# A change to a kernel

A Trainium2 kernel in raw Bass for eight cores. Each change is traced through the code before it is run; then its result is given, and at the end why.

## The inputs

From the reference program:

~~~python
kernel_name = 'mk_vit_tower_cls_d1_tok_img4096_r4_7762e8'
~~~

The reference program's inputs, by name, type and shape, before any split over the cores:

~~~text
x: float32 [32, 128, 64, 2]
cls_tok: float32 [1, 1, 1024]
L0_tok_log_dt: float32 [128, 2]
L0_tok_Lambda: float32 [64, 2]
L0_attn_wq: float32 [1024, 1024]
L0_attn_wk: float32 [256, 1024]
L0_attn_wv: float32 [256, 1024]
L0_attn_wo: float32 [1024, 1024]
L0_ffn_bases: int8 [4, 1024, 1024]
L0_ffn_alphas: float32 [4, 1024, 1]
~~~

## The kernel

This version passes the check below. Parts that the changes do not touch are left out, as marked.

~~~python
import math
from contextlib import ExitStack
import numpy as np
import concourse.bass as bass
from concourse import mybir
F32 = mybir.dt.float32
F32R = mybir.dt.float32r
BF16 = mybir.dt.bfloat16
ALU = mybir.AluOpType
ACT = mybir.ActivationFunctionType
AX = mybir.AxisListType
P = 128
NCORES = 8
BATCH = 32
NB = BATCH // NCORES
T = 128
H = T
D = 1024
NS = 64
IC = D // P
HD = 32
GROUPS = 4
KVW = 256
ROWS = NB * T
NA, NC, ND = 16, 8, 8
NBT = NC * ND
EPS_TOK = 1e-7
EPS_LN = 1e-5
TWO_PI = 2.0 * math.pi
MAGIC = 1.5 * 2.0**23
TURN = 6.283185
NEG = -1.0e30
SCALE = 1.0 / math.sqrt(HD)
K = 4
OB = P // K
NPARTS = 3
PW = 256
# ... lines 38 to 40 left out
HC = 8
STEPS = H // HC
XK = 3
QUARTER = STEPS // 4
CW = 32
def host_constants(core):
    top = np.arange(P) < NS
# ... lines 48 to 58 stand in the diff
    c["mask"] = np.where(k <= q, 0.0, NEG).astype(np.float32)
    inv = 1.0 / 10000.0 ** (np.arange(0, HD, 2, dtype=np.float32) / HD)
    f = np.arange(T + 1, dtype=np.float32)[:, None] * inv[None, :].astype(np.float32)
    emb = np.concatenate([f, f], axis=-1)[1:]
    cos, sin = np.cos(emb).T, np.sin(emb).T
# ... lines 64 to 66 left out
def need(engine, semaphore, value):
    if value > 0:
        engine.wait_ge(semaphore, value)
def quarter_columns(t, blocks, quarter):
    return t[:, blocks, :].rearrange("p i (b q h) -> p i b q h", b=NB, q=4)[:, :, :, quarter, :]
def load_rows(sp, mem, io, steps, dst, loaded):
    for k in range(XK):
        sp.wait_ge(mem["tok_stored"][k], 16 * len(range(k, steps.stop, XK)))
    first, count = steps.start % QUARTER * HC * NB, len(steps) * HC * NB
    src = io["x_tok"][steps.start * HC:steps.stop * HC].rearrange("h b n -> (h b) n")
    sp.dma_start(dst[first:first + count, :], src).then_inc(loaded, 16)
def prelude(nc, mem, io):
    CHUNKS = D // P
# ... lines 80 to 136 stand in the diff
        alpha_part = sb("alpha_part", [P, NBLK, NPARTS], BF16)
        delta = sb("p_delta", [P, OB])
        deltab = sb("p_deltab", [P, OB], BF16)
        pick = sb("pick", [P, NBLK * NPARTS, OB], BF16)
# ... lines 141 to 180 stand in the diff
        u_ready = sem("p_u_ready")
        multiplied = sem("p_multiplied")
        evicted = sem("p_evicted")
        tok_stored = mem["tok_stored"]
        rows_loaded = [sem(f"p_rows_loaded{i}") for i in range(2)]
        half_ready = sem("p_half_ready")
# ... lines 187 to 193 stand in the diff
        low_ready = sem("p_low_ready")
        block = ctx.enter_context(nc.Block())
        def tile_parts(t, half):
            i = slice(4 * half, 4 * half + 4)
# ... lines 198 to 212 stand in the diff
                    eshift[:, e0:e0 + ne].unsqueeze(1).broadcast_to([P, H, ne]))
        cut = lambda t, i, n: grid(t[:, i * HC * n:(i + 1) * HC * n], n)
        def b_product(C, Dd, i):
            return (cut(C, i, NC).unsqueeze(3).broadcast_to([P, HC, NC, ND]),
                    cut(Dd, i, ND).unsqueeze(2).broadcast_to([P, HC, NC, ND]))
        def g_product(U, A, i):
            return (cut(U, i, NB).unsqueeze(3).broadcast_to([P, HC, NB, NA]),
                    cut(A, i, NA).unsqueeze(2).broadcast_to([P, HC, NB, NA]))
        b_view = lambda t: t.rearrange("p (h c d) -> p h c d", h=HC, c=NC)
        g_view = lambda t: t.rearrange("p (h c a) -> p h c a", h=HC, c=NB)
# ... lines 223 to 232 stand in the diff
            for half in range(2):
                there, here = slice(NS * half, NS * half + NS), slice(NS * (1 - half), NS * (1 - half) + NS)
                sp.dma_start(w2[there], io["W"][here]).then_inc(w_loaded, 16)
            def store_weights(p):
                sp.wait_ge(wf_copied, 2 * p + 2)
                sp.dma_start(io["wf"][p], wfs[p % 2][:]).then_inc(wf_stored[p % 2], 16)
            store_weights(0)
            store_weights(1)
            for name in ("ident", "mask", "rope"):
# ... lines 242 to 248 stand in the diff
                    sp.wait_ge(wf_stored[q % 2], 32)
                    load_rows(sp, mem, io, steps, rows[q + 1], rows_loaded[q])
                else:
                    sp.wait_ge(turned, 2)
# ... lines 253 to 260 stand in the diff
                    n = PANEL_AFTER.index(i)
                    sp.dma_start(mem["stage"][n][:], io["panels"][n]).then_inc(mem["panel_loaded"][n], 16)
# ... lines 263 to 329 stand in the diff
                             mem["w1"][:, 0].rearrange("p i n -> p (i n)").bitcast(F32),
# ... lines 331 to 396 stand in the diff
                    for half in range(2):
                        act.wait_ge(turned, 2 * t + half + 1)
                        high, _, source = tile_parts(t, half)
                        nc.scalar.activation(high, source, ACT.Copy).then_inc(high_ready, 1)
# ... lines 401 to 406 stand in the diff
        def _(dve):
            n = [0]
            def link(ins):
                n[0] += 1
# ... lines 411 to 499 stand in the diff
                    high, low, source = tile_parts(t, half)
                    V.tensor_tensor(low, source, high.bitcast(F32), ALU.subtract).then_inc(low_ready, 1)
            for i in range(STEPS):
                if i == LOW_AFTER:
# ... lines 504 to 518 stand in the diff
                            ALU.subtract).then_inc(mem["split_low"], 1)
# ... lines 520 to 555 stand in the diff
                        wide = r.stop
                        for k in range(4):
                            c = (4 * half + k) * P
                            last = nc.tensor.transpose(pX[half][:, k * wide:(k + 1) * wide], rows[t][r, c:c + P],
                                                       mem["ident"][r, 0:wide])
                        last.then_inc(turned, 1)
UNIT = [(0, 0), (1, 0), (0, 1), (1, 1)] + [(b, kb) for b in range(2, NB) for kb in range(2)]
UNITS = len(UNIT)
KEY_PARTS = (slice(0, 2), slice(2, 4))
CLS = NB
VECTOR_SPLITS = range(F_PANEL - 1)
STATS = {"ns": "n", "ms": "m"}
# ... lines 568 to 608 left out
    last = UNITS - 1
# ... lines 610 to 618 left out
    bank, before, latest, turn = {}, {}, {}, 0
# ... lines 620 to 636 left out
def transformer(nc, mem, io):
# ... lines 638 to 650 left out
    with ExitStack() as ctx:
        sb = lambda n, s, d=F32: ctx.enter_context(nc.sbuf_tensor(n, s, d))
        sem = lambda n: ctx.enter_context(nc.semaphore(n))
# ... lines 654 to 659 left out
        xc = mem["xc"]
# ... lines 661 to 667 left out
        rstd = [sb(f"rstd{i}", [P, 1]) for i in range(2)]
        minus_half = mem["minus_half"]
        with ExitStack() as early:
            QT = early.enter_context(nc.sbuf_tensor("QT", [P, IC, ROWS], F32))
# ... lines 672 to 676 left out
        V = sb("V", [P, NB, KVW // HD, VE])
# ... lines 678 to 683 left out
        top = [sb(f"top{i}", [P, 16]) for i in range(2)]
# ... lines 685 to 691 left out
        pS = [ctx.enter_context(nc.psum_tensor(f"pS{j}", [P, 4 * T], F32)) for j in range(2)]
        pT = [ctx.enter_context(nc.psum_tensor(f"pT{j}", [P, 4 * T], F32)) for j in range(2)]
# ... lines 694 to 699 left out
        var_ready = sem("var_ready")
        rstd_ready = sem("rstd_ready")
# ... lines 702 to 862 left out
        def _(dve):
            V_ = nc.vector
            n = [0]
            def link(ins):
                n[0] += 1
                ins.then_inc(chain, 1)
                dve.wait_ge(chain, n[0])
# ... lines 870 to 907 left out
            for step in SEQ:
# ... lines 909 to 958 left out
                elif number is not None:
# ... lines 960 to 982 left out
                    else:
# ... lines 984 to 986 left out
                        V_.tensor_tensor(res, bank[0:CW, 0:width], res, ALU.add).then_inc(item_taken, 1)
        @block.tensor
        def _(pe):
# ... lines 990 to 996 left out
            X = (th, tl)
            C = (ch, cl)
            def key_part(block, quarters):
                W = (wh[place_of(K_PANEL)], wl[place_of(K_PANEL)])
# ... lines 1001 to 1004 left out
            def item(step):
# ... lines 1006 to 1010 left out
                if panel is not None:
                    pe.wait_ge(split_low, panel + 1)
                    W = (wh[place_of(panel)], wl[place_of(panel)])
# ... lines 1014 to 1057 left out
                last.then_inc(item_ready, 1)
            for step in SEQ:
# ... lines 1060 to 1065 left out
                elif kind == "sc":
# ... lines 1067 to 1075 left out
                    last.then_inc(scored, 1)
                elif kind == "t":
# ... lines 1078 to 1083 left out
                    last.then_inc(pt_ready, 1)
                elif kind == "pv":
# ... lines 1086 to 1094 left out
                    last.then_inc(pv_done, 1)
def build(nc, io):
    with ExitStack() as ctx:
        io["x_tok"] = nc.dram_tensor("x_tok", [H, NB, D], F32, kind="Internal").ap()
        io["wf"] = nc.dram_tensor("wf", [D // PW, P, IC, PW], F32, kind="Internal").ap()
        mem = {"stage": [ctx.enter_context(nc.sbuf_tensor(f"stage{i}", [P, IC * PW], F32)) for i in range(2)],
               "panel_loaded": [ctx.enter_context(nc.semaphore(f"panel_loaded{i}")) for i in range(2)]}
        for name, shape in (("xc", [P, D]), ("ident", [P, P]), ("mask", [P, T]), ("rope", [P, 2 * T]), ("minus_half", [P, 1])):
            mem[name] = ctx.enter_context(nc.sbuf_tensor(name, shape, F32))
        with ExitStack() as early:
            mem["mag"] = early.enter_context(nc.sbuf_tensor("mag", [P, 2 * IC * PW], F32))
# ... lines 1106 to 1109 left out
        mem["last_tokens"] = ctx.enter_context(nc.sbuf_tensor("last_tokens", [P, HC * NBT], F32))
        mem["xn"] = [ctx.enter_context(nc.sbuf_tensor(f"xn{i}", [P, D], F32)) for i in range(2)]
        for name in ("const_loaded", "xc_loaded", "split_high", "split_low"):
            mem[name] = ctx.enter_context(nc.semaphore(name))
        mem["tok_stored"] = [ctx.enter_context(nc.semaphore(f"tok_stored{i}")) for i in range(XK)]
        mem["rows_loaded"] = [ctx.enter_context(nc.semaphore(f"rows_loaded{i}")) for i in range(2)]
        prelude(nc, mem, io)
        transformer(nc, mem, io)
def kernel(x, cls_tok, L0_tok_log_dt, L0_tok_Lambda, L0_attn_wq, L0_attn_wk, L0_attn_wv, L0_attn_wo,
# ... lines 1119 to 1121 left out
    lay = np.ascontiguousarray
    f = lambda a: np.asarray(a)
    heads = lambda w: w.reshape(2, 4, GROUPS, HD, -1).transpose(0, 2, 1, 3, 4).reshape(D, -1)
    wq, wk, wv, wo = f(L0_attn_wq), f(L0_attn_wk), f(L0_attn_wv), f(L0_attn_wo)
# ... lines 1126 to 1128 left out
    turn = lambda a, c, axis: np.concatenate(np.split(a, [P * c], axis=axis)[::-1], axis=axis)
    cores = []
    for c in range(NCORES):
        bases = turn(turn(f(L0_ffn_bases), c, 1), c, 2)
        alphas = turn(f(L0_ffn_alphas), c, 1)
# ... lines 1134 to 1146 stand in the diff
    for name, a in cores[0].items():
        io[name] = nc.dram_tensor("in_" + name, a.shape, mybir.dt.from_np(a.dtype), kind="ExternalInput").ap()
    io["out"] = nc.dram_tensor("out_tokens", (NB, T, D), F32, kind="ExternalOutput").ap()
    io["out_cls"] = nc.dram_tensor("out_cls", (CW, P), F32, kind="ExternalOutput").ap()
# ... lines 1151 to 1157 left out
~~~

## The check

Each version is built for the chip and then run in the instruction-level simulator with its race detector on. The run must end, and the outputs must be finite and agree with the reference within bounds. A version can fail by a data race, a semaphore race, a deadlock, NaN or inf, wrong values, a read of memory that it has not written, or a refusal by the build. The simulator fills memory that was never written with NaN and refuses most reads of bytes that still belong to an earlier tile.

## Change 1, to the kernel above

~~~diff
--- before.py
+++ after.py
@@ -48,11 +48,13 @@
     c = {}
     a_first = P // NBT * core
     e = np.concatenate([np.arange(ND), ND * np.arange(NC), NBT * ((np.arange(NA) + a_first) % NA)])
-    c["exps"] = np.tile(e.astype(np.float32), (P, 1))
+    exps = np.tile(e.astype(np.float32), (P, 1))
     half_pi = math.pi / 2
-    upper = [-TURN, half_pi, -TURN, 0, -1, 1, half_pi, 1, -1]
-    lower = [TURN, 0, -TURN, half_pi, 1, -1, half_pi, -1, 1]
-    c["signs"] = np.array([upper if x else lower for x in top], np.float32)
+    root = math.sqrt(EPS_TOK) / 2
+    upper = [-TURN, half_pi, -TURN, 0, -1, 1, half_pi, 1, -1, root, EPS_LN]
+    lower = [TURN, 0, -TURN, half_pi, 1, -1, half_pi, -1, 1, root, EPS_LN]
+    signs = np.array([upper if x else lower for x in top], np.float32)
+    c["small"] = np.concatenate([exps, signs], axis=1)
     c["ident"] = np.eye(P, dtype=np.float32)
     c["delta"] = np.tile(np.eye(OB, dtype=np.float32), (K, 1))
     q, k = np.arange(T)[:, None], np.arange(T)[None, :]
@@ -80,57 +82,60 @@
     PER = P // OB
     NBASE = 4
     DEEP = 3
+    LATE = 6
     START = (0, 2 * QUARTER - 1, 3 * QUARTER - 1)
-    SQUARE, NORM, TURN_ROWS, MEAN, HIGH, RSTD = 1, 2, 4, 4, 5, 5
+    SQUARE, NORM, TURN_ROWS, HIGH, RSTD = 1, 2, 4, 5, 5
     LOW_AFTER = 9
     after = lambda i, lag: [t for t, first in enumerate(START) if min(first + lag, STEPS - 1) == i]
     before = lambda i, lag: [t for t, first in enumerate(START) if min(first + lag, STEPS) == i]
     PANEL_AFTER = (2, 6)
-    VECTOR_B2 = (3, 7, 11)
     SPLIT_AFTER = (6, 10)
+    CHUNK_AFTER = {0: LATE, 2: LATE + 1}
+    STORE_AFTER = 3
     with ExitStack() as ctx:
         sb = lambda n, s, d=F32: ctx.enter_context(nc.sbuf_tensor(n, s, d))
         sem = lambda n: ctx.enter_context(nc.semaphore(n))
+        NE = ND + NC + NA
+        NSMALL = 2 + NE + 11
         logdt = sb("logdt", [P, 2, H])
         dt = sb("dt", [P, 2, H])
-        lam = sb("lam", [P, 2])
-        NE = ND + NC + NA
-        exps = sb("p_exps", [P, NE])
+        small = sb("small", [P, NSMALL])
+        lam, exps, signs = small[:, 0:2], small[:, 2:2 + NE], small[:, 2 + NE:NSMALL]
         eshift = sb("eshift", [P, NE])
-        signs = sb("p_signs", [P, 9])
         g = sb("g", [P, 5])
+        lam2 = sb("lam2", [P, 2])
         a = sb("a", [P, 2, H])
         turns = sb("turns", [P, H])
         z = sb("z", [P, 2, 2, H])
-        SZ = {"Y": 4 * H, "D": H * ND, "C": H * NC, "A": H * NA}
-        OFF = {"Y": 0, "D": 4 * H, "C": 4 * H + H * ND, "A": 4 * H + H * (ND + NC)}
-        PH = sum(SZ.values())
-        phase = sb("phase", [P, PH])
+        SZ = {"D": H * ND, "C": H * NC, "A": H * NA}
+        OFF = {"D": 0, "C": H * ND, "A": H * (ND + NC)}
+        phase = sb("phase", [P, sum(SZ.values())])
+        phase_y = sb("phase_y", [P, 4 * H])
         mag = mem["mag"]
-        D1 = sb("D1", [P, H * ND])
+        D1a = sb("D1a", [P, H * ND])
         C1 = sb("C1", [P, H * NC])
         C2 = sb("C2", [P, H * NC])
         A1 = sb("A1", [P, H * NA])
-        D2 = phase[:, OFF["D"]:OFF["D"] + SZ["D"]]
-        A2 = phase[:, OFF["A"]:OFF["A"] + SZ["A"]]
-        em = sb("em", [P, 2, H])
         early = lambda k, first, n: mem["stage"][k][:, first:first + n]
+        two = lambda t: t.rearrange("p (r h) -> p r h", r=2)
         sin_y = early(1, 0, 4 * H)
-        tmp = [early(1, (4 + 2 * i) * H, 2 * H).rearrange("p (r h) -> p r h", r=2) for i in range(4)]
+        tanh = two(early(1, 4 * H, 2 * H))
+        half2 = two(early(1, 6 * H, 2 * H))
+        tanh2 = early(1, 8 * H, H)
+        root2 = early(1, 9 * H, H)
+        den = early(1, 10 * H, H)
+        inv = early(1, 11 * H, H)
         w1, w2 = early(1, 12 * H, H * NB), early(0, 0, H * NB)
         ut = early(0, H * NB, H * NB)
-        nd_re = sb("nd_re", [P, 2, H])
-        nd_im = sb("nd_im", [P, 2, H])
-        y = sb("y", [P, 2, H])
-        y2 = sb("y2", [P, 3, H])
-        F = sb("F", [P, 2, H])
-        FS = sb("FS", [P, 2, H])
-        U1 = sb("U1", [P, H * NB])
+        m = sb("m", [P, 2, 2, H])
+        cr = sb("cr", [P, 2, H])
+        cp = sb("cp", [P, 2, H])
         U2 = sb("U2", [P, H * NB])
         work = sb("work", [P, 4 * DEEP, HC * NBT])
         B1, B2, G, G2 = ([work[:, DEEP * k + i, :] for i in range(DEEP)] for k in range(4))
         whole = work[:].rearrange("p k n -> p (k n)")
-        xk = [mem["last_tokens"][0:NB * NA, :] if i == (STEPS - 1) % XK else sb(f"xk{i}", [NB * NA, HC * NBT])
+        PAIRS = HC // 2
+        xk = [(mem["last_tokens"] if i == (STEPS - 1) % XK else sb(f"xk{i}", [P, PAIRS * NBT]))[:, 0:PAIRS * NBT]
               for i in range(XK)]
         NBLK = D // OB
         alpha = [sb(f"alpha{i}", [P, NBLK]) for i in range(NPARTS)]
@@ -141,40 +146,57 @@
         base = [t[:].rearrange("p (b n) -> p b n", b=PER) for t in mem["base"]]
         wfs = [sb(f"wfs{i}", [P, IC, PW]) for i in range(2)]
         rows = [mem["xn"][0]] + [wfs[t % 2][:].rearrange("p i n -> p (i n)")[:, 0:D] for t in range(2)]
-        unused = mag[:, IC * PW:IC * PW + D]
+        unused = D1a
         total = sb("p_total", [P, 1])
         mean = sb("p_mean", [P, 1])
+        shift = sb("p_shift", [P, 1])
         squares = sb("p_squares", [P, 1])
         var = sb("p_var", [P, 1])
         rstd = sb("p_rstd", [P, 1])
         bias = sb("p_bias", [P, 1])
         pW = [ctx.enter_context(nc.psum_tensor(f"pW{i}", [P, IC, P], F32)) for i in range(2)]
-        pK = [ctx.enter_context(nc.psum_tensor(f"pK{i}", [P, HC * NBT], F32)) for i in range(2)]
-        pX = [ctx.enter_context(nc.psum_tensor(f"pX{i}", [P, 4 * P], F32)) for i in range(2)]
+        flat = [t[:].rearrange("p i n -> p (i n)") for t in pW]
+        pK = [flat[0][:, 512 * i:512 * i + PAIRS * NBT] for i in range(2)]
+        pX = [flat[1][:, 512 * i:512 * i + 4 * P] for i in range(2)]
+        pD = ctx.enter_context(nc.psum_tensor("pD", [P, H * ND], F32))
+        pU = ctx.enter_context(nc.psum_tensor("pU", [P, 512], F32))
+        pG = ctx.enter_context(nc.psum_tensor("pG", [P, 512], F32))
         loaded = sem("p_loaded")
         alpha_loaded = sem("p_alpha_loaded")
         w_loaded = sem("p_w_loaded")
         base_loaded = [sem(f"p_base_loaded{i}") for i in range(NBASE)]
+        parts_ready = sem("p_parts_ready")
         pick_ready = sem("p_pick_ready")
         wf_ready = sem("p_wf_ready")
         wf_copied = sem("p_wf_copied")
         wf_stored = [sem(f"p_wf_stored{i}") for i in range(2)]
+        small_ready = sem("p_small_ready")
         dt_ready = sem("p_dt_ready")
         a_ready = sem("p_a_ready")
         z_ready = sem("p_z_ready")
         tanh_ready = sem("p_tanh_ready")
+        tanh2_ready = sem("p_tanh2_ready")
         mag_ready = sem("p_mag_ready")
         turns_ready = sem("p_turns_ready")
         a_phase = sem("p_a_phase")
-        phase_ready = sem("p_phase_ready")
-        abs_ready = sem("p_abs_ready")
-        sin_ready = sem("p_sin_ready")
+        a_round = sem("p_a_round")
+        y_phase = sem("p_y_phase")
+        d_phase = sem("p_d_phase")
+        c_phase = sem("p_c_phase")
+        a_reduced = sem("p_a_reduced")
+        y_sin = sem("p_y_sin")
+        half2_ready = sem("p_half2_ready")
+        c_sin = sem("p_c_sin")
+        d_abs = sem("p_d_abs")
+        d_sin = sem("p_d_sin")
+        a_abs = sem("p_a_abs")
+        a_sin = sem("p_a_sin")
+        d1_scaled = sem("p_d1_scaled")
         scaled = sem("p_scaled")
+        a_scaled = sem("p_a_scaled")
         chain = sem("p_vector_chain")
-        pool_chain = sem("p_pool_chain")
         b1_ready = sem("p_b1_ready")
         b2_ready = sem("p_b2_ready")
-        b2_vector = sem("p_b2_vector_ready")
         g1_ready = sem("p_g1_ready")
         g2_ready = sem("p_g2_ready")
         g_ready = sem("p_g_ready")
@@ -187,7 +209,9 @@
         total_ready = sem("p_total_ready")
         mean_ready = sem("p_mean_ready")
         squares_ready = sem("p_squares_ready")
+        var_ready = sem("p_var_ready")
         rstd_ready = sem("p_rstd_ready")
+        bias_ready = sem("p_bias_ready")
         rows_ready = sem("p_rows_ready")
         turned = sem("p_turned")
         high_ready = sem("p_high_ready")
@@ -198,15 +222,16 @@
             if t == 0:
                 return mem["ch"][:, i, :], mem["cl"][:, i, :], pX[half][:, 0:4 * CW].rearrange("p (i c) -> p i c", i=4)
             return (quarter_columns(mem["th"], i, t - 1), quarter_columns(mem["tl"], i, t - 1),
-                    pX[half][:].rearrange("p (i h b) -> p i b h", i=4, b=NB))
+                    pX[half].rearrange("p (i h b) -> p i b h", i=4, b=NB))
         tile_rows = lambda t: slice(0, CW) if t == 0 else slice(0, P)
         grid = lambda v, ne: v.rearrange("p (h e) -> p h e", e=ne)
         E0 = {"D": 0, "C": ND, "A": ND + NC}
         NEXP = {"D": ND, "C": NC, "A": NA}
-        A_CUT = SZ["A"] // 4
-        part = lambda t, n: t[:, OFF[n]:OFF[n] + SZ[n]]
-        MOFF = {n: OFF[n] - SZ["Y"] for n in "DCA"}
-        mpart = lambda n: mag[:, MOFF[n]:MOFF[n] + SZ[n]]
+        part = lambda n: phase[:, OFF[n]:OFF[n] + SZ[n]]
+        mpart = lambda n: mag[:, OFF[n]:OFF[n] + SZ[n]]
+        D2, A2 = part("D"), part("A")
+        A_CUTS = 4
+        a_cut = lambda t, k: t[:, SZ["A"] // A_CUTS * k:SZ["A"] // A_CUTS * (k + 1)]
         def outer(v, n):
             e0, ne = E0[n], NEXP[n]
             return (v.unsqueeze(2).broadcast_to([P, H, ne]),
@@ -223,10 +248,6 @@
         @block.sync
         def _(sp):
             sp.dma_start(logdt[:], io["log_dt"].partition_broadcast(P)).then_inc(loaded, 16)
-            for half in range(2):
-                sp.dma_start(lam[NS * half:NS * half + NS, :], io["Lambda"]).then_inc(loaded, 16)
-            sp.dma_start(exps[:], io["exps"]).then_inc(loaded, 16)
-            sp.dma_start(signs[:], io["signs"]).then_inc(loaded, 16)
             sp.dma_start(alpha[0][:], io["alphas"]).then_inc(alpha_loaded, 16)
             sp.dma_start(delta[:], io["delta"]).then_inc(alpha_loaded, 16)
             sp.dma_start(w1[:], io["W"]).then_inc(w_loaded, 16)
@@ -242,7 +263,6 @@
                 sp.dma_start(mem[name][:], io[name]).then_inc(mem["const_loaded"], 16)
             sp.dma_start(mem["xc"][:], io["cls"].partition_broadcast(P)).then_inc(mem["xc_loaded"], 16)
             store_weights(2)
-            store_weights(3)
             def load_quarter(q):
                 steps = range(QUARTER * q, QUARTER * (q + 1))
                 if q < 2:
@@ -253,8 +273,10 @@
                     load_rows(sp, mem, io, steps if q == 2 else steps[:-1], mem["xn"][q - 2], mem["rows_loaded"][q - 2])
             for i in range(STEPS):
                 sp.wait_ge(evicted, i + 1)
-                dst = io["x_tok"][i * HC:(i + 1) * HC].rearrange("h b (a p) -> (b a) h p", p=NBT)
-                sp.dma_start(dst, xk[i % XK][:].rearrange("r (h p) -> r h p", p=NBT)).then_inc(tok_stored[i % XK], 16)
+                dst = io["x_tok"][i * HC:(i + 1) * HC].rearrange("(q r) b (a p) -> (r b a) q p", r=2, p=NBT)
+                sp.dma_start(dst, xk[i % XK].rearrange("r (q p) -> r q p", p=NBT)).then_inc(tok_stored[i % XK], 16)
+                if i == STORE_AFTER:
+                    store_weights(3)
                 if i % QUARTER == 0 and i > 0:
                     load_quarter(i // QUARTER - 1)
                 if i in PANEL_AFTER:
@@ -263,67 +285,53 @@
             load_quarter(3)
         @block.gpsimd
         def _(pool):
-            n = [0]
-            def link(ins):
-                n[0] += 1
-                ins.then_inc(pool_chain, 1)
-                pool.wait_ge(pool_chain, n[0])
             G_ = nc.gpsimd
             def load_bases(c):
                 need(pool, wf_ready, c - NBASE + 1)
                 pool.dma_start(base[c % NBASE][:], io["bases"][:, PER * c:PER * (c + 1)]).then_inc(
                     base_loaded[c % NBASE], 16)
             G_.memset(mem["minus_half"][:], -0.5).then_inc(half_ready, 1)
-            pool.wait_ge(half_ready, 1)
-            pool.wait_ge(loaded, 80)
             for c in range(NBASE):
                 load_bases(c)
-            pool.wait_ge(alpha_loaded, 32)
-            link(G_.tensor_copy(deltab[:], delta[:]))
-            for k in range(NPARTS):
-                link(G_.tensor_copy(alpha_part[:, :, k], alpha[k][:]))
-                if k + 1 < NPARTS:
-                    link(G_.tensor_tensor(alpha[k + 1][:], alpha[k][:], alpha_part[:, :, k], ALU.subtract))
+            pool.wait_ge(half_ready, 1)
             v = alpha_part[:].rearrange("p b r -> p (b r)")
             def make_pick(chunks):
                 cols = slice(NPARTS * PER * chunks.start, NPARTS * PER * chunks.stop)
                 shape = [P, cols.stop - cols.start, OB]
                 G_.tensor_tensor(pick[:, cols], deltab[:].unsqueeze(1).broadcast_to(shape),
                                  v[:, cols].unsqueeze(2).broadcast_to(shape), ALU.mult).then_inc(pick_ready, 1)
+            pool.wait_ge(parts_ready, 1)
             make_pick(range(0, 2))
+            make_pick(range(2, CHUNKS))
             pool.wait_ge(turns_ready, 1)
-            G_.tensor_tensor(grid(part(phase, "A"), NA), *outer(turns[:], "A"), ALU.mult).then_inc(a_phase, 1)
+            G_.tensor_tensor(grid(A2, NA), *outer(turns[:], "A"), ALU.mult).then_inc(a_phase, 1)
             load_bases(NBASE)
-            make_pick(range(2, CHUNKS))
+            pool.wait_ge(a_round, 1)
+            G_.tensor_tensor(A2, A2, whole[:, 0:SZ["A"]], ALU.subtract).then_inc(a_reduced, 1)
             load_bases(NBASE + 1)
             pool.wait_ge(mag_ready, 1)
-            for k, (t, name) in enumerate(((C1, "C"), (C2, "C"), (D2, "D"), (D1, "D"))):
-                pool.wait_ge(sin_ready, 2 + k)
-                G_.tensor_tensor(t[:], t[:], mpart(name), ALU.mult).then_inc(scaled, 1)
-                if k < 2:
-                    load_bases(NBASE + 2 + k)
-            pool.wait_ge(sin_ready, 6)
-            G_.tensor_tensor(A1[:, A_CUT:], A1[:, A_CUT:], mpart("A")[:, A_CUT:], ALU.mult).then_inc(scaled, 1)
-            pool.wait_ge(scaled, 5)
+            for k, t in enumerate((C1, C2)):
+                pool.wait_ge(c_sin, k + 1)
+                G_.tensor_tensor(t[:], t[:], mpart("C"), ALU.mult).then_inc(scaled, 1)
+                load_bases(NBASE + 2 + k)
+            pool.wait_ge(d_sin, 2)
+            G_.tensor_tensor(D2, D2, mpart("D"), ALU.mult).then_inc(scaled, 1)
+            for t in range(2):
+                pool.wait_ge(a_sin, t + 1)
+                G_.tensor_tensor((A1[:], A2)[t], (A1[:], A2)[t], mpart("A"), ALU.mult).then_inc(a_scaled, 1)
+            pool.wait_ge(scaled, 3)
+            pool.wait_ge(a_scaled, 2)
             pool.wait_ge(u_ready, 1)
             def norm_parts(i):
-                for t in before(i, MEAN):
-                    r = tile_rows(t)
-                    pool.wait_ge(total_ready, t + 1)
-                    G_.tensor_scalar(mean[r], total[r], -1.0 / D, None, ALU.mult).then_inc(mean_ready, 1)
                 for t in before(i, RSTD):
                     r = tile_rows(t)
-                    pool.wait_ge(squares_ready, t + 1)
-                    pool.wait_ge(mean_ready, t + 1)
-                    link(G_.tensor_scalar(var[r], squares[r], 1.0 / D, EPS_LN, ALU.mult, ALU.add))
-                    link(G_.tensor_tensor(rstd[r], var[r], mem["minus_half"][r], ALU.pow))
-                    G_.tensor_tensor(bias[r], mean[r], rstd[r], ALU.mult).then_inc(rstd_ready, 1)
+                    pool.wait_ge(var_ready, t + 1)
+                    G_.tensor_tensor(rstd[r], var[r], mem["minus_half"][r], ALU.pow).then_inc(rstd_ready, 1)
             for i in range(STEPS):
                 norm_parts(i)
                 need(pool, multiplied, i - DEEP + 1)
+                G_.tensor_tensor(b_view(B2[i % DEEP]), *b_product(C2, D2, i), ALU.mult).then_inc(b2_ready, 1)
                 G_.tensor_tensor(g_view(G2[i % DEEP]), *g_product(U2, A2, i), ALU.mult).then_inc(g2_ready, 1)
-                if i not in VECTOR_B2:
-                    G_.tensor_tensor(b_view(B2[i % DEEP]), *b_product(C2, D2, i), ALU.mult).then_inc(b2_ready, 1)
             norm_parts(STEPS)
             pool.wait_ge(mem["split_high"], 2)
             G_.tensor_tensor(mem["w1"][:, 1].rearrange("p i n -> p (i n)"), mem["stage"][1][:],
@@ -331,66 +339,87 @@
                              ALU.subtract).then_inc(mem["split_low"], 1)
         @block.scalar
         def _(act):
-            act.wait_ge(loaded, 80)
+            act.dma_start(small[:], io["small"]).then_inc(loaded, 16)
+            act.wait_ge(loaded, 32)
             nc.scalar.activation(dt[:], logdt[:], ACT.Exp).then_inc(dt_ready, 1)
             act.wait_ge(z_ready, 1)
-            nc.scalar.activation(em[:], z[:, :, 0, :], ACT.Tanh, scale=0.5).then_inc(tanh_ready, 1)
+            nc.scalar.activation(tanh, z[:, :, 0, :], ACT.Tanh, scale=0.5).then_inc(tanh_ready, 1)
             act.wait_ge(a_ready, 1)
-            for name in "DCA":
+            def magnitudes(name):
                 for e in range(NEXP[name]):
                     last = nc.scalar.activation(grid(mpart(name), NEXP[name])[:, :, e], a[:, 0, :], ACT.Exp,
                                                 scale=eshift[:, E0[name] + e:E0[name] + e + 1])
-            last.then_inc(mag_ready, 1)
+                last.then_inc(mag_ready, 1)
             def copy_weights(n):
                 p = n // 2
                 act.wait_ge(wf_ready, n + 1)
                 if n % 2 == 0:
                     need(act, wf_stored[p % 2], 16 * (p // 2))
-                nc.scalar.activation(wfs[p % 2][:, :, P * (n % 2):P * (n % 2) + P], pW[n % 2][:],
+                nc.scalar.activation(wfs[p % 2][:, :, P * (n % 2):P * (n % 2) + P], pW[min(n, LATE) % 2 if n < LATE else 1][:],
                                      ACT.Copy).then_inc(wf_copied, 1)
-            act.wait_ge(phase_ready, 1)
-            nc.scalar.activation(sin_y[:], part(phase, "Y"), ACT.Sin, scale=TURN).then_inc(sin_ready, 1)
+            act.wait_ge(tanh_ready, 1)
+            nc.scalar.activation(tanh2, tanh[:, 1], ACT.Square).then_inc(tanh2_ready, 1)
+            nc.scalar.activation(root2, tanh[:, 1], ACT.Square, scale=-math.sqrt(EPS_TOK) / 2,
+                                 bias=signs[:, 9:10]).then_inc(tanh2_ready, 1)
+            magnitudes("D")
+            magnitudes("C")
+            magnitudes("A")
+            act.wait_ge(y_phase, 1)
+            nc.scalar.activation(sin_y, phase_y[:], ACT.Sin, scale=TURN).then_inc(y_sin, 1)
+            act.wait_ge(y_sin, 1)
+            nc.scalar.activation(half2, two(sin_y[:, 2 * H:4 * H]), ACT.Square).then_inc(half2_ready, 1)
+            act.wait_ge(d_phase, 1)
+            nc.scalar.activation(D1a[:], D2, ACT.Abs).then_inc(d_abs, 1)
             copy_weights(0)
-            nc.scalar.activation(D1[:], part(phase, "D"), ACT.Abs).then_inc(abs_ready, 1)
+            act.wait_ge(c_phase, 2)
             for k, t in enumerate((C1, C2)):
                 nc.scalar.activation(t[:], t[:], ACT.Sin, scale=signs[:, 2 * k:2 * k + 1],
-                                     bias=signs[:, 2 * k + 1:2 * k + 2]).then_inc(sin_ready, 1)
+                                     bias=signs[:, 2 * k + 1:2 * k + 2]).then_inc(c_sin, 1)
+            act.wait_ge(d_abs, 1)
+            nc.scalar.activation(pD[:], D1a[:], ACT.Sin, scale=-TURN, bias=signs[:, 6:7]).then_inc(d_sin, 1)
+            nc.scalar.activation(D2, D2, ACT.Sin, scale=TURN).then_inc(d_sin, 1)
             copy_weights(1)
-            act.wait_ge(abs_ready, 1)
-            nc.scalar.activation(D2[:], part(phase, "D"), ACT.Sin, scale=TURN).then_inc(sin_ready, 1)
-            nc.scalar.activation(D1[:], D1[:], ACT.Sin, scale=-TURN, bias=signs[:, 6:7]).then_inc(sin_ready, 1)
+            act.wait_ge(a_reduced, 1)
+            nc.scalar.activation(A1[:], A2, ACT.Abs).then_inc(a_abs, 1)
+            act.wait_ge(a_abs, 1)
             copy_weights(2)
-            act.wait_ge(phase_ready, 2)
-            nc.scalar.activation(A1[:], part(phase, "A"), ACT.Abs).then_inc(abs_ready, 1)
-            act.wait_ge(abs_ready, 2)
-            nc.scalar.activation(A1[:], A1[:], ACT.Sin, scale=-TURN, bias=signs[:, 6:7]).then_inc(sin_ready, 1)
+            nc.scalar.activation(A1[:], A1[:], ACT.Sin, scale=-TURN, bias=signs[:, 6:7]).then_inc(a_sin, 1)
             copy_weights(3)
-            nc.scalar.activation(A2[:], part(phase, "A"), ACT.Sin, scale=TURN).then_inc(sin_ready, 1)
-            for n in range(4, CHUNKS):
+            nc.scalar.activation(A2, A2, ACT.Sin, scale=TURN).then_inc(a_sin, 1)
+            for n in range(4, LATE):
                 copy_weights(n)
+            n_var = [0]
             for i in range(STEPS):
                 act.wait_ge(multiplied, i + 1)
                 need(act, tok_stored[i % XK], 16 * (i // XK))
-                nc.scalar.activation(xk[i % XK][:], pK[i % 2][0:NB * NA, :], ACT.Copy).then_inc(evicted, 1)
+                nc.scalar.activation(xk[i % XK], pK[i % 2], ACT.Copy).then_inc(evicted, 1)
+                if i in CHUNK_AFTER:
+                    copy_weights(CHUNK_AFTER[i])
                 for t in after(i, 0):
                     r = tile_rows(t)
                     if t == 0:
                         act.wait_ge(mem["xc_loaded"], 16)
-                        act.wait_ge(u_ready, 1)
-                        act.wait_ge(scaled, 5)
+                        act.wait_ge(d1_scaled, 1)
                     else:
                         act.wait_ge(rows_loaded[t - 1], 16)
-                    need(act, rstd_ready, t)
+                    need(act, rows_ready, t)
                     nc.scalar.activation(unused[r], (mem["xc"] if t == 0 else rows[t])[r], ACT.Copy,
                                          accum_out=total[r]).then_inc(total_ready, 1)
+                    act.wait_ge(total_ready, t + 1)
+                    nc.scalar.activation(shift[r], total[r], ACT.Copy, scale=-1.0 / (32 * D)).then_inc(mean_ready, 1)
+                    nc.scalar.activation(mean[r], total[r], ACT.Copy, scale=-1.0 / D).then_inc(mean_ready, 1)
                 for t in after(i, SQUARE):
                     r = tile_rows(t)
-                    act.wait_ge(mean_ready, t + 1)
-                    nc.scalar.activation(unused[r], (mem["xc"] if t == 0 else rows[t])[r], ACT.Square, bias=mean[r],
-                                         accum_out=squares[r]).then_inc(squares_ready, 1)
+                    act.wait_ge(mean_ready, 2 * t + 2)
+                    nc.scalar.activation(unused[r], (mem["xc"] if t == 0 else rows[t])[r], ACT.Square, scale=1.0 / 32,
+                                         bias=shift[r], accum_out=squares[r]).then_inc(squares_ready, 1)
+                    act.wait_ge(squares_ready, t + 1)
+                    nc.scalar.activation(var[r], squares[r], ACT.Identity, bias=signs[r, 10:11]).then_inc(var_ready, 1)
                 for t in after(i, NORM):
                     r = tile_rows(t)
                     act.wait_ge(rstd_ready, t + 1)
+                    nc.scalar.activation(bias[r], mean[r], ACT.Copy, scale=rstd[r]).then_inc(bias_ready, 1)
+                    act.wait_ge(bias_ready, t + 1)
                     nc.scalar.activation(rows[t][r], (mem["xc"] if t == 0 else rows[t])[r], ACT.Identity, scale=rstd[r],
                                          bias=bias[r]).then_inc(rows_ready, 1)
                 for t in after(i, HIGH):
@@ -401,6 +430,9 @@
                 if i in SPLIT_AFTER:
                     k = SPLIT_AFTER.index(i)
                     act.wait_ge(mem["panel_loaded"][k], 16)
+                    if k == 0:
+                        act.wait_ge(scaled, 3)
+                        act.wait_ge(a_scaled, 2)
                     nc.scalar.activation(mem[f"w{k}"][:, 0].rearrange("p i n -> p (i n)"), mem["stage"][k][:],
                                          ACT.Copy).then_inc(mem["split_high"], 1)
         @block.vector
@@ -411,89 +443,101 @@
                 ins.then_inc(chain, 1)
                 dve.wait_ge(chain, n[0])
             V = nc.vector
-            dve.wait_ge(loaded, 80)
+            dve.wait_ge(loaded, 32)
+            dve.wait_ge(dt_ready, 1)
             link(V.tensor_scalar(g[:, 0:1], lam[:, 0:1], 0.0, None, ALU.is_gt))
+            for i in range(2):
+                V.tensor_scalar(a[:, i, :], dt[:, i, :], lam[:, i:i + 1], None, ALU.mult)
+            link(V.tensor_scalar(g[:, 4:5], g[:, 0:1], -2.0, 1.0, ALU.mult, ALU.add))
+            link(V.tensor_scalar(z[:, 0], a[:], g[:, 4:5], None, ALU.mult))
+            V.tensor_scalar(z[:, 1], z[:, 0], float(D), None, ALU.mult).then_inc(z_ready, 1)
             V.tensor_scalar(g[:, 1:2], g[:, 0:1], -float(ND - 1), None, ALU.mult)
             V.tensor_scalar(g[:, 2:3], g[:, 0:1], -float(ND * (NC - 1)), None, ALU.mult)
-            V.tensor_scalar(g[:, 3:4], g[:, 0:1], -float(NBT * (NA - 1)), None, ALU.mult)
-            link(V.tensor_scalar(g[:, 4:5], g[:, 0:1], -2.0, 1.0, ALU.mult, ALU.add))
+            link(V.tensor_scalar(g[:, 3:4], g[:, 0:1], -float(NBT * (NA - 1)), None, ALU.mult))
             for k, name in enumerate("DCA"):
                 e = slice(E0[name], E0[name] + NEXP[name])
                 last = V.tensor_scalar(eshift[:, e], exps[:, e], g[:, k + 1:k + 2], None, ALU.add)
-            link(last)
-            dve.wait_ge(dt_ready, 1)
-            for i in range(2):
-                last = V.tensor_scalar(a[:, i, :], dt[:, i, :], lam[:, i:i + 1], None, ALU.mult)
-            link(last)
-            V.tensor_scalar(z[:, 0], a[:], g[:, 4:5], None, ALU.mult).then_inc(a_ready, 1)
+            last.then_inc(a_ready, 1)
+            dve.wait_ge(a_ready, 1)
             V.tensor_scalar(turns[:], a[:, 1, :], 1.0 / TWO_PI, None, ALU.mult).then_inc(turns_ready, 1)
-            dve.wait_ge(turns_ready, 1)
-            dve.wait_ge(a_ready, 1)
-            V.tensor_scalar(z[:, 1], z[:, 0], float(D), None, ALU.mult).then_inc(z_ready, 1)
+            turns_p = pG[:, 0:H]
+            link(V.tensor_scalar(turns_p, a[:, 1, :], 1.0 / TWO_PI, None, ALU.mult))
+            k_d, k_y, k_c = whole[:, 2048:3072], whole[:, 3072:3584], whole[:, 3584:4608]
+            k_a = whole[:, 0:SZ["A"]]
+            link(V.tensor_tensor(grid(pD[:], ND), *outer(turns_p, "D"), ALU.mult))
+            dve.wait_ge(alpha_loaded, 32)
+            V.tensor_copy(deltab[:], delta[:])
+            for k in range(NPARTS):
+                last = V.tensor_copy(alpha_part[:, :, k], alpha[k][:])
+                if k + 1 < NPARTS:
+                    link(last)
+                    link(V.tensor_tensor(alpha[k + 1][:], alpha[k][:], alpha_part[:, :, k], ALU.subtract))
+            last.then_inc(parts_ready, 1)
+            link(V.tensor_scalar(k_d, pD[:], MAGIC, MAGIC, ALU.add, ALU.subtract))
+            V.tensor_tensor(D2, pD[:], k_d, ALU.subtract).then_inc(d_phase, 1)
             dve.wait_ge(z_ready, 1)
-            yv = part(phase, "Y").rearrange("p (s r h) -> p s r h", s=2, r=2)
+            yv = pU[:].rearrange("p (s r h) -> p s r h", s=2, r=2)
             V.tensor_scalar(yv[:, 0], z[:, :, 1, :], 1.0 / TWO_PI, None, ALU.mult)
-            V.tensor_scalar(yv[:, 1], z[:, :, 1, :], 0.5 / TWO_PI, None, ALU.mult)
-            def reduced(names):
-                lo, hi = OFF[names[0]], OFF[names[-1]] + SZ[names[-1]]
-                for name in names:
-                    if name in "DC":
-                        last = V.tensor_tensor(grid(part(phase, name), NEXP[name]), *outer(turns[:], name), ALU.mult)
-                if names == "A":
-                    dve.wait_ge(a_phase, 1)
-                else:
-                    link(last)
-                k = whole[:, 0:hi - lo]
-                link(V.tensor_scalar(k, phase[:, lo:hi], MAGIC, MAGIC, ALU.add, ALU.subtract))
-                return V.tensor_tensor(phase[:, lo:hi], phase[:, lo:hi], k, ALU.subtract)
-            link(reduced("YDC"))
+            link(V.tensor_scalar(yv[:, 1], z[:, :, 1, :], 0.5 / TWO_PI, None, ALU.mult))
+            link(V.tensor_scalar(k_y, pU[:], MAGIC, MAGIC, ALU.add, ALU.subtract))
+            V.tensor_tensor(phase_y[:], pU[:], k_y, ALU.subtract).then_inc(y_phase, 1)
+            f_c = part("C")
+            link(V.tensor_tensor(grid(f_c, NC), *outer(turns_p, "C"), ALU.mult))
+            link(V.tensor_scalar(k_c, f_c, MAGIC, MAGIC, ALU.add, ALU.subtract))
+            link(V.tensor_tensor(f_c, f_c, k_c, ALU.subtract))
             for k, t in enumerate((C1, C2)):
-                f = part(phase, "C")
-                last = V.scalar_tensor_tensor(t[:], f, signs[:, 4 + k:5 + k], f, ALU.mult, ALU.max)
-            last.then_inc(phase_ready, 1)
-            reduced("A").then_inc(phase_ready, 1)
-            dve.wait_ge(tanh_ready, 1)
-            link(V.tensor_scalar(tmp[1][:], em[:], -1.0, 1.0, ALU.mult, ALU.add))
-            link(V.reciprocal(tmp[1][:], tmp[1][:]))
-            link(V.scalar_tensor_tensor(em[:], em[:], 2.0, tmp[1][:], ALU.mult, ALU.mult))
-            yy = sin_y[:].rearrange("p (s r h) -> p s r h", s=2, r=2)
-            dve.wait_ge(sin_ready, 1)
-            V.tensor_tensor(tmp[1][:], yy[:, 1], yy[:, 1], ALU.mult)
-            link(V.tensor_scalar(tmp[2][:], em[:], 1.0, None, ALU.add))
-            V.tensor_tensor(nd_im[:], tmp[2][:], yy[:, 0], ALU.mult)
-            link(V.tensor_tensor(tmp[1][:], tmp[1][:], tmp[2][:], ALU.mult))
-            link(V.scalar_tensor_tensor(nd_re[:], tmp[1][:], -2.0, em[:], ALU.mult, ALU.add))
-            V.tensor_scalar(tmp[3][:, 0], nd_im[:, 1], lam[:, 1:2], None, ALU.mult)
-            link(V.tensor_scalar(tmp[3][:, 1], nd_im[:, 1], lam[:, 0:1], None, ALU.mult))
-            V.scalar_tensor_tensor(y[:, 0], nd_re[:, 1], lam[:, 0:1], tmp[3][:, 0], ALU.mult, ALU.subtract)
-            link(V.scalar_tensor_tensor(y[:, 1], nd_re[:, 1], lam[:, 1:2], tmp[3][:, 1], ALU.mult, ALU.add))
-            link(V.tensor_tensor(y2[:, 0:2], y[:], y[:], ALU.mult))
-            link(V.scalar_tensor_tensor(y2[:, 2], y2[:, 0], EPS_TOK, y2[:, 1], ALU.add, ALU.add))
-            link(V.reciprocal(y2[:, 2], y2[:, 2]))
-            V.tensor_tensor(tmp[0][:, 0], nd_re[:, 0], y[:, 0], ALU.mult)
-            V.tensor_tensor(tmp[0][:, 1], nd_im[:, 0], y[:, 0], ALU.mult)
-            V.tensor_tensor(em[:, 0], nd_im[:, 0], y[:, 1], ALU.mult)
-            link(V.tensor_tensor(em[:, 1], nd_re[:, 0], y[:, 1], ALU.mult))
-            V.tensor_tensor(tmp[1][:, 0], tmp[0][:, 0], em[:, 0], ALU.add)
-            link(V.tensor_tensor(tmp[1][:, 1], tmp[0][:, 1], em[:, 1], ALU.subtract))
-            link(V.tensor_tensor(F[:], tmp[1][:], y2[:, 2:3].broadcast_to([P, 2, H]), ALU.mult))
-            V.tensor_scalar(FS[:, 0], F[:, 0], signs[:, 7:8], None, ALU.mult)
-            link(V.tensor_scalar(FS[:, 1], F[:, 1], signs[:, 8:9], None, ALU.mult))
+                V.scalar_tensor_tensor(t[:], f_c, signs[:, 4 + k:5 + k], f_c, ALU.mult, ALU.max).then_inc(c_phase, 1)
+            dve.wait_ge(a_phase, 1)
+            V.tensor_scalar(k_a, A2, MAGIC, MAGIC, ALU.add, ALU.subtract).then_inc(a_round, 1)
+            ps = two(pU[:, 0:2 * H])
+            qs = two(pU[:, 2 * H:4 * H])
+            ws, xs = two(pG[:, 0:2 * H]), two(pG[:, 2 * H:4 * H])
+            dve.wait_ge(tanh2_ready, 2)
+            V.tensor_tensor(lam2[:, 0:1], lam[:, 0:1], lam[:, 0:1], ALU.mult)
+            link(V.tensor_tensor(lam2[:, 1:2], lam[:, 1:2], lam[:, 1:2], ALU.mult))
+            V.tensor_tensor(lam2[:, 0:1], lam2[:, 0:1], lam2[:, 1:2], ALU.add)
+            V.tensor_scalar(ps, tanh, 1.0, None, ALU.add)
+            link(V.tensor_scalar(qs, tanh, -1.0, 1.0, ALU.mult, ALU.add))
+            dve.wait_ge(half2_ready, 1)
+            link(V.tensor_tensor(ws, half2, ps, ALU.mult))
+            sv = two(sin_y[:, 0:2 * H])
+            V.scalar_tensor_tensor(m[:, 1], ps, 0.5, sv, ALU.mult, ALU.mult)
+            link(V.tensor_tensor(m[:, 0], tanh, ws, ALU.subtract))
+            V.tensor_scalar(xs[:, 0], m[:, 1, 1], lam[:, 1:2], None, ALU.mult)
+            link(V.tensor_scalar(xs[:, 1], m[:, 1, 1], lam[:, 0:1], None, ALU.mult))
+            vs = ws
+            V.scalar_tensor_tensor(vs[:, 0], m[:, 0, 1], lam[:, 0:1], xs[:, 0], ALU.mult, ALU.subtract)
+            V.scalar_tensor_tensor(vs[:, 1], m[:, 0, 1], lam[:, 1:2], xs[:, 1], ALU.mult, ALU.add)
+            u_den = ps[:, 1]
+            link(V.tensor_scalar(u_den, tanh2, -1.0, 1.0, ALU.mult, ALU.add))
+            link(V.tensor_tensor(u_den, half2[:, 1], u_den, ALU.mult))
+            link(V.tensor_tensor(u_den, u_den, tanh2, ALU.add))
+            link(V.scalar_tensor_tensor(den, u_den, lam2[:, 0:1], root2, ALU.mult, ALU.add))
+            link(V.tensor_tensor(ps[:, 0], den, qs[:, 0], ALU.mult))
+            link(V.reciprocal(inv, ps[:, 0]))
+            V.tensor_tensor(qs[:, 1], inv, qs[:, 1], ALU.mult)
+            V.tensor_tensor(xs, m[:, :, 0], vs[:, 0:1].broadcast_to([P, 2, H]), ALU.mult)
+            link(V.tensor_tensor(cr[:], m[:, :, 0], vs[:, 1:2].broadcast_to([P, 2, H]), ALU.mult))
+            V.tensor_tensor(cp[:, 0], xs[:, 0], cr[:, 1], ALU.add)
+            link(V.tensor_tensor(cp[:, 1], xs[:, 1], cr[:, 0], ALU.subtract))
+            F = ws
+            link(V.tensor_tensor(F, cp[:], qs[:, 1:2].broadcast_to([P, 2, H]), ALU.mult))
             per_image = lambda t: t.unsqueeze(2).broadcast_to([P, H, NB])
-            wv = lambda t: grid(t[:], NB)
+            wv = lambda t: grid(t, NB)
             dve.wait_ge(w_loaded, 48)
-            V.tensor_tensor(wv(U1), wv(w1), per_image(FS[:, 0]), ALU.mult)
-            V.tensor_tensor(wv(U2), wv(w1), per_image(FS[:, 1]), ALU.mult)
+            V.scalar_tensor_tensor(wv(pU[:]), per_image(F[:, 1]), signs[:, 8:9], wv(w1), ALU.mult, ALU.mult)
+            link(V.tensor_tensor(wv(ut), wv(w2), per_image(F[:, 0]), ALU.mult))
+            link(V.tensor_tensor(U2[:], pU[:], ut, ALU.subtract))
+            V.scalar_tensor_tensor(wv(pU[:]), per_image(F[:, 0]), signs[:, 7:8], wv(w1), ALU.mult, ALU.mult)
             link(V.tensor_tensor(wv(ut), wv(w2), per_image(F[:, 1]), ALU.mult))
-            link(V.tensor_tensor(U1[:], U1[:], ut[:], ALU.subtract))
-            link(V.tensor_tensor(wv(ut), wv(w2), per_image(F[:, 0]), ALU.mult))
-            link(V.tensor_tensor(U2[:], U2[:], ut[:], ALU.subtract))
-            dve.wait_ge(mag_ready, 1)
-            dve.wait_ge(sin_ready, 7)
-            V.tensor_tensor(A2[:], A2[:], mpart("A"), ALU.mult)
-            V.tensor_tensor(A1[:, :A_CUT], A1[:, :A_CUT], mpart("A")[:, :A_CUT], ALU.mult).then_inc(u_ready, 1)
+            V.tensor_tensor(pU[:], pU[:], ut, ALU.subtract).then_inc(u_ready, 1)
+            dve.wait_ge(mag_ready, 3)
+            dve.wait_ge(d_sin, 1)
+            V.tensor_tensor(pD[:], pD[:], mpart("D"), ALU.mult).then_inc(d1_scaled, 1)
             dve.wait_ge(u_ready, 1)
-            dve.wait_ge(scaled, 5)
+            dve.wait_ge(d1_scaled, 1)
+            dve.wait_ge(scaled, 3)
+            dve.wait_ge(a_scaled, 1)
             def low_parts(t):
                 for half in range(2):
                     dve.wait_ge(high_ready, 2 * t + half + 1)
@@ -504,15 +548,14 @@
                     low_parts(0)
                 u = i % DEEP
                 need(dve, multiplied, i - DEEP + 1)
-                V.tensor_tensor(b_view(B1[u]), *b_product(C1, D1, i), ALU.mult).then_inc(b1_ready, 1)
-                if i in VECTOR_B2:
-                    V.tensor_tensor(b_view(B2[u]), *b_product(C2, D2, i), ALU.mult).then_inc(b2_vector, 1)
-                V.tensor_tensor(g_view(G[u]), *g_product(U1, A1, i), ALU.mult).then_inc(g1_ready, 1)
+                need(dve, g_ready, i)
+                V.tensor_tensor(g_view(pG[:]), *g_product(pU[:], A1, i), ALU.mult).then_inc(g1_ready, 1)
+                V.tensor_tensor(b_view(B1[u]), *b_product(C1, pD, i), ALU.mult).then_inc(b1_ready, 1)
                 dve.wait_ge(g1_ready, i + 1)
                 dve.wait_ge(g2_ready, i + 1)
-                V.tensor_tensor(G[u], G[u], G2[u], ALU.add).then_inc(g_ready, 1)
+                V.tensor_tensor(G[u], pG[:], G2[u], ALU.add).then_inc(g_ready, 1)
             low_parts(1)
-            dve.wait_ge(squares_ready, len(START))
+            dve.wait_ge(var_ready, len(START))
             dve.wait_ge(mem["split_high"], 1)
             V.tensor_tensor(mem["w0"][:, 1].rearrange("p i n -> p (i n)"), mem["stage"][0][:],
                             mem["w0"][:, 0].rearrange("p i n -> p (i n)").bitcast(F32),
@@ -520,36 +563,42 @@
             low_parts(2)
         @block.tensor
         def _(pe):
-            for n in range(CHUNKS):
+            def weights(n):
                 pe.wait_ge(pick_ready, 1 if n < 2 else 2)
                 pe.wait_ge(base_loaded[n % NBASE], 16 * (n // NBASE + 1))
-                need(pe, wf_copied, n - 1)
+                need(pe, wf_copied, n - 1 if n <= LATE else n)
                 for b in range(PER):
                     for i in range(IC):
                         for k in range(NPARTS):
-                            last = nc.tensor.matmul(pW[n % 2][:, i, OB * b:OB * (b + 1)],
+                            last = nc.tensor.matmul(pW[n % 2 if n < LATE else 1][:, i, OB * b:OB * (b + 1)],
                                                     base[n % NBASE][:, b, P * i:P * (i + 1)],
                                                     pick[:, NPARTS * (PER * n + b) + k, :],
                                                     start=(k == 0), stop=(k == NPARTS - 1))
                 last.then_inc(wf_ready, 1)
+            for n in range(LATE):
+                weights(n)
             pe.wait_ge(mem["const_loaded"], 48)
+            pe.wait_ge(wf_copied, LATE - 1)
             for i in range(STEPS):
                 u = i % DEEP
                 pe.wait_ge(b1_ready, i + 1)
-                by_vector = len([k for k in VECTOR_B2 if k <= i])
-                need(pe, b2_ready, i + 1 - by_vector)
-                need(pe, b2_vector, by_vector)
+                pe.wait_ge(b2_ready, i + 1)
                 pe.wait_ge(g_ready, i + 1)
                 need(pe, evicted, i - 1)
-                for h in range(HC):
-                    cols = slice(h * NBT, (h + 1) * NBT)
+                for q in range(PAIRS):
                     for k, b in enumerate((B1, B2)):
-                        last = nc.tensor.matmul(pK[i % 2][0:NB * NA, cols],
-                                                G[u][:, h * NB * NA:(h + 1) * NB * NA], b[u][:, cols],
-                                                start=(k == 0), stop=(k == 1))
+                        for r in range(2):
+                            h = 2 * q + r
+                            last = nc.tensor.matmul(pK[i % 2][64 * r:64 * r + NB * NA, q * NBT:(q + 1) * NBT],
+                                                    G[u][:, h * NB * NA:(h + 1) * NB * NA],
+                                                    b[u][:, h * NBT:(h + 1) * NBT], start=(k == 0), stop=(k == 1))
                 last.then_inc(multiplied, 1)
+                if i in CHUNK_AFTER:
+                    weights(CHUNK_AFTER[i])
                 for t in after(i, TURN_ROWS):
                     pe.wait_ge(rows_ready, t + 1)
+                    if t == 0:
+                        pe.wait_ge(wf_copied, CHUNKS)
                     for half in range(2):
                         need(pe, low_ready, 2 * (t - 1) + half + 1)
                         r = tile_rows(t)
@@ -1134,13 +1183,13 @@
         arrays = {
             "W": lay(f(x)[NB * c:NB * (c + 1)].transpose(3, 2, 1, 0)).reshape(P, H * NB),
             "log_dt": lay(f(L0_tok_log_dt).T),
-            "Lambda": lay(f(L0_tok_Lambda)),
             "cls": lay(turn(f(cls_tok).reshape(D), c, 0)),
             "panels": lay(np.concatenate([panels(turn(wqkv, c, 0)), panels(turn(wot, c, 1))])),
             "bases": lay(bases.reshape(K, D // OB, OB, D).transpose(0, 2, 1, 3)).reshape(P, D // OB, D),
             "alphas": lay(alphas.reshape(K, D // OB, OB).transpose(0, 2, 1)).reshape(P, D // OB),
         }
         arrays.update(host_constants(c))
+        arrays["small"] = lay(np.concatenate([np.tile(f(L0_tok_Lambda), (2, 1)), arrays["small"]], axis=1))
         cores.append(arrays)
     nc = bacc.Bacc("TRN2", target_bir_lowering=False, num_devices=NCORES)
     io = {}
~~~

### Trace

1. The diff by hunk.
   - Host constants: `exps` and an 11-wide `signs` merge into `small`; Lambda is put in front later, 2 + 32 + 11 = 45 columns.
   - Constants: `LATE = 6`, `CHUNK_AFTER = {0: 6, 2: 7}`, `STORE_AFTER = 3`; `VECTOR_B2` goes.
   - Buffers: `small`, `phase_y`, `D1a`, `m`, `cr`, `cp`, `lam2` come; `em`, `y`, `F`, `U1` and others go. `xk` becomes 128 by 256.
   - PSUM: `pK` becomes views of `pW[0]`, `pX` views of `pW[1]`; `pD`, `pU`, `pG` are new.
   - Semaphores for phases, sines, variance and bias replace the shared ones.
   - Sync: the store of panel 3 moves to i = 3; the x_tok store takes (r b a) rows.
   - Pool: loses the splits and mean; makes every B2.
   - Scalar: gains the small load, squares, mean, variance; copies 6 and 7 move into the loop.
   - Vector: prologue rewritten through PSUM scratch.
   - Tensor: chunks 6 and 7 move into the loop; pK uses both partition halves.

2. Host data. Does `small` match its slices? Lambda tiled twice is [128, 2], then 32 and 11: `NSMALL = 2 + NE + 11` = 45. The slices 0:2, 2:34, 34:45 agree. `signs[:, 9:10]` is root and `10:11` is EPS_LN. `loaded` gets 16 from logdt and 16 from small, and both readers wait for 32, so only both full totals satisfy it. Closed.

3. PSUM total. `pW` is 2 x 1024 fp32 = four banks; `pD` 1024 fp32 = two; `pU` and `pG` one each. That is eight, all there are. `pK[0]` is columns 0:256 of bank 0 and `pK[1]` columns 512:768, bank 1; `pX` takes the two banks of `pW[1]`.

4. The token store. h = 2q + r. In x_tok the strides are h 4096, b 1024, a 64. The group (r b a) has strides 4096, 1024, 64 with 4 x 1024 = 4096 and 16 x 64 = 1024, so it merges to 128 rows at step 64. The matmul places r at partition 64r and q at column 64q, which matches. The printed lines do not show how the transformer uses `last_tokens`, so nothing rests on it.

5. Accumulation in pK. For one q the order is k=0 r=0 start, k=0 r=1 start, k=1 r=0, k=1 r=1. Does the second start clear the first group's bits? By the Trainium skill's page on PSUM, a first matmul clears its bank on only the quadrants it writes; r=0 owns partitions 0-63 and r=1 64-127. The next q's start clears columns whose sums are finished. Closed.

6. Vector operands. Does any instruction take two PSUM tensor inputs, of which the second would read as zeros? `ws`: half2 (SBUF), ps. `m[:, 1]`: ps, sv (SBUF). `vs`: m, xs. `u_den`: half2 or tanh2 with u_den. `den`: u_den, root2. `ps[:, 0]`: den, qs. `qs[:, 1]`: inv, qs. `cp`: xs, cr (SBUF). `F`: cp, qs. `pU`: F, w1. `U2`: pU, ut. Loop: pU with A1, C1 with pD, pG with G2. One PSUM input each. Closed.

7. Vector read-after-write. `vs` is two unlinked writes, followed by linked `u_den` work before its use; `lam2` likewise passes links before `den`; the first `pU` product is followed by a linked `ut`. The last `pU` carries `u_ready`, waited for. pD: ScalarE writes it after `d_phase`, and DVE multiplies after `d_sin` 1. No overlap there.

8. Variance. shift = -total/(32·1024), and the square of x/32 + shift summed gives the sum over 1024 = D, so `squares` is already the mean square; adding EPS_LN gives var. The tanh form 2t/(1-t) is expm1, and root2 is EPS/4·(1-t)², consistent with `den`. Closed.

9. The chunks through pW. PE: `need(pe, wf_copied, n - 1 if n <= LATE else n)`, writing `pW[n % 2 if n < LATE else 1]`.
   - n = 0, 1: no wait; pW[0], pW[1].
   - n = 2: wf_copied 1, so copy 0 has left pW[0].
   - n = 4: 3, copy 2 done, pW[0].
   - n = 5: 4, copy 3 done, pW[1].
   - n = 6: n <= 6 gives 5, meaning copies 0 to 4 are done; the bank pair is pW[1].
   - n = 7: 7, copies 0 to 6 done, pW[1].
   Chunk 6 writes pW[1], whose previous content is chunk 5, also pW[1]. Copy 5 is the sixth increment, while the wait asks for five.

10. Does anything else order copy 5 before `weights(6)`? Copy 5 is `copy_weights(5)` in `for n in range(4, LATE)`, after ScalarE's `a_sin` 2. Before `weights(6)` PE passes these waits:
   - `const_loaded` 48: those DMAs follow `store_weights(1)`, which waited for wf_copied 4; `store_weights(2)`, with 6, comes after them.
   - `wf_copied` LATE - 1 = 5, which protects pK in pW[0] only.
   - step 0: b1_ready 1, b2_ready 1, g_ready 1, and `need(pe, evicted, -1)`, which is no wait.
   - `pick_ready` 2, and base_loaded[2] at 32, whose load waited for wf_ready 3.

11. Could step 0's producers carry it? DVE enters its loop on u_ready, d1_scaled, scaled 3, a_scaled 1. Pool enters on scaled 3, a_scaled 2, u_ready. The latest ScalarE event behind them is `a_sin` 2, issued before copies 4 and 5. `norm_parts(0)` is empty, since the first is at i = 5. Evicted 1, which would follow copy 5, is not waited for until step 2. So no path leads from copy 5 to `weights(6)`.

12. Consequence: on PE the first matmul of chunk 6 may write pW[1] while ScalarE's copy 5 reads it. The PSUM page of the Trainium skill says that two engines on one bank and quadrant collide, and that PSUM must be guarded by semaphores. The accesses cover the same bytes too. The time between them on a given run may be comfortable, but nothing orders them.

13. The rest. `weights(7)` at i = 2 waits for 7; copy 6 sits after eviction 0, so no cycle forms. Copy 7 comes after eviction 2, and panel 3's store at i = 3 waits for 8 after that. Tile 0's transposes wait for `wf_copied` 8 before touching pX in pW[1]. `mag` readers are waited for before w0 is written: scaled 3, a_scaled 2, and d1_scaled at tile 0. No deadlock appears.

14. Weighing. Data, operands and the other handshakes hold. The one fault is the off-by-one wait for chunk 6: five copies where six are needed, with no other path. The forecast is a data race on pW[1] between PE's chunk 6 and ScalarE's copy 5.

Verdict before the run: it fails with a data race (chance of passing: 8 in 100).

### Result

The version failed with a data race.

~~~text
PsumBankConflict: PSUM bank conflict (core 0): PE WRITE(pW1) and the earlier Activation READ(pW1) both use PSUM bank 2, partitions 0-31, and nothing orders them: the earlier instruction is Activation instruction #53 and engine PE is only synchronized with Activation instructions through #52.
Prior Instruction I-286 : ACT Activation wait:S[p_wf_ready]>=6 out=[dt.float32@wfs0_set+128:[[2048, 128], [256, 8], [1, 128]]] in=[dt.float32@pW1_set:[[1024, 128], [1, 1024]], 0, 1, 0] func=ActivationFunctionType.Copy  update:S[p_wf_copied]++1
Current Instruction I-1252 :  PE Matmult wait:S[p_wf_copied]>=5 out=[dt.float32@pW1_set:[[1024, 128], [1, 32]]] in=[dt.bfloat16@pick_set+2304:[[3072, 128], [1, 32]], dt.bfloat16@base2_set:[[4096, 128], [1, 128]]] start_tensor_calc=True stop_tensor_calc=False tile_size=(128, 128) tile_position=(0, 0) 
~~~

## Trying a fix

Step 9 of the trace found this: PE I-1252 writes chunk 6 into `pW1` with `p_wf_copied` at least 5, while Activation I-286, instruction #53, reads chunk 5 there and posts the sixth count. PE knows Activation only through #52. The slip is `n <= LATE`.

~~~diff
--- before.py
+++ after.py
@@ -567,5 +567,5 @@
                 pe.wait_ge(pick_ready, 1 if n < 2 else 2)
                 pe.wait_ge(base_loaded[n % NBASE], 16 * (n // NBASE + 1))
-                need(pe, wf_copied, n - 1 if n <= LATE else n)
+                need(pe, wf_copied, n - 1 if n < LATE else n)
                 for b in range(PER):
                     for i in range(IC):
~~~

Chunk 6 now waits for six copies, so copy 5 has left `pW[1]`; chunk 7 still waits for seven. No cycle forms: copy 5 comes before ScalarE's loop and needs only `wf_ready` 6, which PE posts before its own loop. Chunks 0 to 5 keep their waits, and no space changes. The remaining risk is a fault elsewhere in this large change that the first message hid; the printed handshakes around the scratch and the norm show none. Chance of passing: 86 in 100.

The patched version passed the check.

The run confirms that chunk 6's count was the fault this check reported. It tests the check's inputs, not a chip, where the patched version was not run. The patch cures the fault and gives up only the unsafe overlap of chunk 6 with copy 5. "needs only `wf_ready` 6" holds for copy 5's own wait; before it ScalarE also passes `wf_stored[0]` at 16 for copy 4. The printed lines show no other place to mend.

## Why change 1 failed

The rule that decides the case is on the Trainium skill's PSUM page: two engines on one bank and quadrant collide, so a semaphore must keep them apart. Before the change every chunk alternated between the two buffers, so the wait for n - 1 copies covered the buffer's last reader, copy n - 2. A chip would be harmed if the write and the read overlap; whether they do in time is not run.

The trace in hindsight. Step 9 decided it, and steps 10 and 11 closed the other paths; all three hold. The first result settles the doubt of step 12: the pair is unordered, on the buffer named there. The patched version's pass settles, in the simulator only, the open points of steps 4 and 13, including the use of `last_tokens`, which rested on left-out lines. No second fault was named.

To carry over. When a double-buffered sequence is switched to one fixed buffer, recount the reuse wait at the first item after the switch: if its predecessor in that buffer is now one item back instead of two, it must wait for one more release.
